# A change to a kernel

A Trainium2 kernel in raw Bass for eight cores. Each change is traced through the code before it is run; then its result is given, and at the end why.

## The inputs

From the reference program:

~~~python
kernel_name = 'mk_prb_d1_jaxref_2048_062567'
def setup_inputs(seed: int = 0):
    np.random.seed(seed)
    _w = jnp.asarray
    def _L0_attn_setup():
        import jax, jax.numpy as jnp
        import numpy as np
        N_HEAD = 16
        RMS_EPS = 1.1920929e-07
        def _rotate_half(u):
            u1 = u[..., ::2]
            u2 = u[..., 1::2]
            return jnp.stack((-u2, u1), axis=-1).reshape(u.shape)
        def _rope_sin_cos(T, D):
            inv_freq = 1.0 / 10000.0 ** (jnp.arange(0, D, 2, dtype=jnp.float32) / D)
            t = jnp.arange(T, dtype=jnp.float32)
            freqs = t[:, None] * inv_freq[None, :]
            sin = jnp.repeat(jnp.sin(freqs), 2, axis=-1)
            cos = jnp.repeat(jnp.cos(freqs), 2, axis=-1)
            return (sin[None, None], cos[None, None])
        def _rms_norm(u):
            return u * jax.lax.rsqrt(jnp.mean(u * u, axis=-1, keepdims=True) + RMS_EPS)
        key = jax.random.key(seed)
        k1, k2, k3 = jax.random.split(key, 3)
        B, T, C = (2, 2048, 2048)
        x = jax.random.normal(k1, (B, T, C), dtype=jnp.float32)
        W_qkv = jax.random.normal(k2, (3 * C, C), dtype=jnp.float32) * 0.02
        W_o = jax.random.normal(k3, (C, C), dtype=jnp.float32) * 0.02
        return {'x': x, 'W_qkv': W_qkv, 'W_o': W_o}
    _L0_attn_in = _L0_attn_setup()
    def _L0_ffn_setup():
        import jax, jax.numpy as jnp
        import numpy as np
        NUM_EXPERTS = 32
        TOP_K = 4
        HIDDEN = 2048
        INTER = 768
        key = jax.random.key(seed)
        k1, k2, k3, k4 = jax.random.split(key, 4)
        hidden_states = jax.random.normal(k1, (4, 512, HIDDEN), dtype=jnp.float32)
        gate = jax.random.normal(k2, (HIDDEN, NUM_EXPERTS), dtype=jnp.float32) * 0.02
        gate_up_proj = jax.random.normal(k3, (NUM_EXPERTS, HIDDEN, 2 * INTER), dtype=jnp.float32) * 0.02
        down_proj = jax.random.normal(k4, (NUM_EXPERTS, INTER, HIDDEN), dtype=jnp.float32) * 0.02
        return {'hidden_states': hidden_states, 'gate': gate, 'gate_up_proj': gate_up_proj, 'down_proj': down_proj}
    _L0_ffn_in = _L0_ffn_setup()
    _d = {
        "L0_attn_x": _L0_attn_in["x"],
        "L0_attn_W_qkv": _L0_attn_in["W_qkv"],
        "L0_attn_W_o": _L0_attn_in["W_o"],
        "L0_ffn_gate": _L0_ffn_in["gate"],
        "L0_ffn_gate_up_proj": _L0_ffn_in["gate_up_proj"],
        "L0_ffn_down_proj": _L0_ffn_in["down_proj"],
    }
    _x0 = _d["L0_attn_x"]
    _d["L0_attn_x"] = jax.random.normal(jax.random.fold_in(jax.random.key(seed), 1), (4, 2048, 2048), dtype=_x0.dtype)
    del _x0
    return _d
~~~

## The kernel

This version passes the check below. Parts that the changes do not touch are left out, as marked.

~~~python
import numpy as np
import ml_dtypes
import concourse.bass as bass
import concourse.mybir as mybir
from concourse.bass_utils import run_bass_kernel_spmd
F32 = mybir.dt.float32
BF16 = mybir.dt.bfloat16
U32 = mybir.dt.uint32
I32 = mybir.dt.int32
AF = mybir.ActivationFunctionType
ALU = mybir.AluOpType
AX = mybir.AxisListType
P = 128
D = 2048
H = 16
HD = 128
TOWN = 1024
TSEQ = 2048
NE = 32
FI = 768
KD = D // P
KF = FI // P
NT = TOWN // P
NTS = TSEQ // P
NB = 2 * NE
NPC = 6
# ... lines 27 to 33 stand in the diff
SB_BASE = 16512
SB_TOP = 229344
def attention_steps():
    out = []
    for p in range(H // 2):
        out += [("V", p, tt) for tt in range(NTS // 2)]
        for h in (2 * p, 2 * p + 1):
            out += [("Q", h, t) for t in range(6)] + [("QP", h, 0), ("QS", h, 0)]
            out += [("S", h, c) for c in range(NSC)] + [("SF", h, 0)]
    return out
def output_steps():
    return [("W", og, tb) for og in range(4) for tb in range(NT)]
def piece_step(b, i):
    return ("GU", b, i) if i < 4 else ("DN", b, i - 4)
def expert_steps():
    out = [("TX", 0, 0)]
    for e in range(NE):
        m, x = 2 * e, 2 * e + 1
        out.append(piece_step(m, 0))
        if e > 0:
            out.append(("DN", m - 1, 1))
        out += [("TX", x, 0), piece_step(m, 1), piece_step(x, 0), piece_step(m, 2), piece_step(x, 1),
                piece_step(m, 3), piece_step(x, 2), ("HT", m, 0), piece_step(m, 4), piece_step(x, 3),
                piece_step(m, 5)]
        if e + 1 < NE:
            out.append(("TX", m + 2, 0))
# ... lines 60 to 78 stand in the diff
        for g in range(2) for i in range(4 * g + 4) for half in range(2)]
ENTS = [en for g in range(2) for en in ENTS if en[0] == g]
NEN = len(ENTS)
GEND = [max(t for t in range(NEN) if ENTS[t][0] == g) for g in range(2)]
MASKED = [en[3] for en in ENTS]
NMASK = sum(MASKED)
def bank_uses():
    m, a, f = {}, {}, {}
    nm, na, nf = 0, [0, 0, 0, 0], [0, 0, 0, 0]
    for i in range(NTS):
        for half in range(2):
            m["LN", i, half] = (nm % 4, nm // 4)
            nm += 1
    for kind, u, v in SCHED:
        keys = {"TX": [("TX", u, 0), ("TX", u, 1)], "GU": [("GU", u, v)], "HT": [("HT", u, 0)],
                "DN": [("DN", u, 2 * v), ("DN", u, 2 * v + 1)]}.get(kind, [])
# ... lines 95 to 106 left out
        elif kind == "W":
            fixed = [(("W", u, v), (u * NT + v) % 4)]
# ... lines 109 to 115 left out
MU, AU, AF_COUNT = bank_uses()
GU_ORDER = [(u, v) for kind, u, v in SCHED if kind == "GU"]
def build_nc():
    nc = bass.Bass("TRN2", target_bir_lowering=False)
    x_d = nc.dram_tensor("x_tiles", [NTS, P, D], F32, kind="ExternalInput")
    watt_d = nc.dram_tensor("watt", [64, P, 2048], F32, kind="ExternalInput")
    gate_d = nc.dram_tensor("gate", [D, 32], F32, kind="ExternalInput")
    wall_d = nc.dram_tensor("wall", [NE * NPC * P, PW], F32, kind="ExternalInput")
    rtc_d = nc.dram_tensor("rtc", [P, 64], F32, kind="ExternalInput")
    tokc_d = nc.dram_tensor("tokc", [P, 128], U32, kind="ExternalInput")
    tab0_d = nc.dram_tensor("tab0", [P * NB, 4], U32, kind="ExternalInput")
    rope_d = nc.dram_tensor("rope", [2, P, TSEQ], BF16, kind="ExternalInput")
    mask_d = nc.dram_tensor("maskm", [2, P, P], BF16, kind="ExternalInput")
    constb_d = nc.dram_tensor("constb", [4, P, P], BF16, kind="ExternalInput")
    fconst_d = nc.dram_tensor("fconst", [P, 8], F32, kind="ExternalInput")
    ao_d = nc.dram_tensor("ao_scr", [H, P, TOWN], BF16)
    xn_d = nc.dram_tensor("xn_scr", [TOWN, D], BF16)
    tab_d = nc.dram_tensor("tab_scr", [P * NB, 4], U32)
    y4_d = [nc.dram_tensor(f"y4_scr{i}", [4 * TOWN, D // 2], F32) for i in range(2)]
    out_d = nc.dram_tensor("out", [NT, P, D], F32, kind="ExternalOutput")
    def at(name, shape, dtype, off):
        esz = {BF16: 2, F32: 4, U32: 4, I32: 4}[dtype]
        nbytes = int(np.prod(shape[1:])) * esz
        assert SB_BASE + off + nbytes <= SB_TOP, (name, off, nbytes)
        return nc.alloc_sbuf_tensor_at(name, shape, dtype, offset=SB_BASE + off)
    xnT = at("xnT", [P, KD * TSEQ], BF16, 0)
    resid = at("resid", [P, NT * D], F32, 0)
    RING = 65536
    ring = [at(f"ring{i}", [P, PW], BF16, RING + i * 12288) for i in range(NR)]
    WR = RING + NR * 12288
    wring = [at(f"wring{i}", [P, 2048], BF16, WR + i * 4096) for i in range(NW)]
    AT = WR + NW * 4096
    vbuf = at("vbuf", [P, NTS * 256], BF16, AT)
    kf = at("kf", [P, TSEQ], BF16, AT + 8192)
    qf = at("qf", [P, TOWN], BF16, AT + 12288)
    q_sb = [at(f"q_sb{i}", [P, 512], BF16, AT + 14336 + i * 1024) for i in range(2)]
    qa = [at(f"qa{i}", [P, 512], F32, AT + 16384 + i * 2048) for i in range(2)]
    attnT = [at(f"attnT{i}", [P, 512], BF16, AT + 16384 + i * 1024) for i in range(4)]
    qb = at("qb", [P, 512], F32, AT + 20480)
    rbln = at("rbln", [P, 512], F32, AT + 22528)
    rstd = at("rstd", [P, 512], BF16, AT + 24576)
    rope = at("rope_sb", [P, 2 * TSEQ], BF16, AT + 25600)
    attn_out = at("attn_out", [P, H * TOWN], BF16, AT)
    C0 = AT + 33792
    atst = [at(f"atst{i}", [P, 512], BF16, C0 + i * 1024) for i in range(2)]
    M0 = C0 + 2048
    xT = [at(f"xT{i}", [P, D], BF16, M0 + i * 4096) for i in range(2)]
    yb = [at(f"yb{i}", [P, D // 2], F32, M0 + 8192 + i * 4096) for i in range(2)]
    xg = at("xg", [P, D], BF16, M0 + 16384)
    hb = [at(f"hb{i}", [P, FI], BF16, M0 + 20480 + i * 1536) for i in range(2)]
# ... lines 166 to 174 stand in the diff
    identb = at("identb", [P, P], BF16, C1)
    permb = at("permb", [P, P], BF16, C1 + 256)
    onesb2d = at("onesb2d", [P, P], BF16, C1 + 512)
    trib = at("trib", [P, P], BF16, C1 + 768)
    maskm = at("maskm_sb", [P, 2 * P], BF16, C1 + 1024)
    tabS = at("tabS", [P, 4 * NB], U32, C1 + 1536)
    widx = at("widx", [P, 6 * 33], U32, C1 + 2560)
    rtc = at("rtc_sb", [P, 64], F32, C1 + 3360)
    fconst = at("fconst_sb", [P, 8], F32, C1 + 3680)
    pay = at("pay", [P, 128], U32, C1 + 3712)
    rowi = at("rowi", [P, 32], U32, C1 + 4224)
    gateb = at("gateb", [P, KD * 32], BF16, C1 + 4352)
    RT = AT + 8192
# ... lines 188 to 214 left out
    sem = lambda n: ES.enter_context(nc.semaphore(n))
    m_full = [sem(f"m_full{i}") for i in range(4)]
    m_free = [sem(f"m_free{i}") for i in range(4)]
    a_full = [sem(f"a_full{i}") for i in range(4)]
    a_free = [sem(f"a_free{i}") for i in range(4)]
    c_const = sem("c_const")
    c_rope = sem("c_rope")
    c_id = sem("c_id")
    c_fc = sem("c_fc")
# ... lines 224 to 230 stand in the diff
    rt_ex = sem("rt_ex")
    rt_m = sem("rt_m")
    rk_pe = sem("rk_pe")
    rt_tab = sem("rt_tab")
    rt_in = sem("rt_in")
    tab_pre = sem("tab_pre")
    tab_sc = sem("tab_sc")
    tab_in = sem("tab_in")
    w_in = [sem(f"w_in{i}") for i in range(NW)]
# ... lines 240 to 250 left out
    res_in = sem("res_in")
    r_in = [sem(f"r_in{i}") for i in range(NR)]
    rx_in = [sem(f"rx_in{i}") for i in range(NR)]
    xg_in = sem("xg_in")
# ... lines 255 to 261 stand in the diff
        return xnT[:, k * TSEQ + c0: k * TSEQ + c0 + n]
    def x_half(half, i):
# ... lines 264 to 269 stand in the diff
        if kind == "W":
            return 48 + 4 * u + v
# ... lines 272 to 277 stand in the diff
        bank, n = MU[key]
        engine.wait_ge(m_free[bank], n + 1)
    def a_filled(engine, *key):
        engine.wait_ge(a_full[AU[key][0]], AF_COUNT[key])
    def a_read(engine, *key):
        bank, n = AU[key]
        engine.wait_ge(a_free[bank], n + 1)
    def pe_ln(tensor, i):
        tensor.wait_ge(ln_out, i + 1)
        for half in range(2):
            bank, n = MU["LN", i, half]
            if n:
# ... lines 290 to 296 stand in the diff
        for half in range(2):
            m_read(tensor, "LN", i, half)
    def pe_logits(tensor):
        tensor.wait_ge(gate_in, 16)
        for tb in range(NT):
            for k in range(KD):
                mm = tensor.matmul(out=PA[3][:, tb * 32:(tb + 1) * 32], lhsT=xcols(k, tb * P, P),
# ... lines 304 to 312 left out
    def pe_v(tensor, p, tt):
        bank, n = AU["V", p, tt]
        w0 = w_piece("V", p, 0)
        if tt == 0:
            for w in (w0, w0 + 1):
                tensor.wait_ge(w_in[w % NW], w_count(w))
        if n:
            tensor.wait_ge(a_free[bank], n)
        for s in range(2):
            for k in range(KD):
                mm = tensor.matmul(out=PA[bank][:, s * 256:(s + 1) * 256],
                                   lhsT=xcols(k, (2 * tt + s) * P, P),
                                   rhs=wring[(w0 + k // 8) % NW][:, (k % 8) * 256:(k % 8 + 1) * 256],
# ... lines 326 to 332 left out
        bank, n = AU["SS", h, t]
# ... lines 334 to 338 left out
    def pe_q(tensor, h, t):
# ... lines 340 to 343 left out
        w = w_piece("Q" if t < 2 else "K", h, 0)
        if t in (0, 2):
            tensor.wait_ge(w_in[w % NW], w_count(w))
        bank, n = AU["Q", h, t]
# ... lines 348 to 350 left out
        for k in range(KD):
            mm = tensor.matmul(out=PA[bank][:], lhsT=wring[w % NW][:, k * HD:(k + 1) * HD],
# ... lines 353 to 384 left out
                          start=True, stop=True, skip_group_check=True).then_inc(a_full[bank], 1)
    def pe_w(tensor, og, tb):
        if (og, tb) == (0, 0):
            tensor.wait_ge(ao_in, 16)
# ... lines 389 to 399 stand in the diff
        tensor.wait_ge(xg_in, 16 * (b + 1))
        for half in range(2):
            bank, n = MU["TX", b, half]
            tensor.wait_ge(m_free[bank], n)
            for k in range(8):
                tr = tensor.transpose(out=PMb[bank][:, k * P:(k + 1) * P],
                                      in_=xg[:, (8 * half + k) * P:(8 * half + k + 1) * P],
                                      identity=identb[:])
            tr.then_inc(m_full[bank], 1)
    def pe_piece_in(tensor, b, i):
        n = NPC * (b // 2) + i
        if b % 2:
            tensor.wait_ge(rx_in[n % NR], 16 * (n // NR + 1))
        else:
            tensor.wait_ge(r_in[n % NR], 16 * (n // NR + 1))
        return ring[n % NR]
    def pe_gu(tensor, b, i):
        buf = pe_piece_in(tensor, b, i)
        if i == 0:
            m_read(tensor, "TX", b, 0)
            m_read(tensor, "TX", b, 1)
        bank, n = MU["GU", b, i]
        tensor.wait_ge(m_free[bank], n)
        for k in range(KD):
            mm = tensor.matmul(out=PM[bank][:, 0:384], lhsT=xT[b % 2][:, k * P:(k + 1) * P],
                               rhs=buf[:, k * 384:(k + 1) * 384], start=(k == 0), stop=(k == KD - 1))
        mm.then_inc(m_full[bank], 1)
    def pe_ht(tensor, b):
        for i in range(4):
            m_read(tensor, "GU", b, i)
        bank, n = MU["HT", b, 0]
        tensor.wait_ge(m_free[bank], n)
        for j in range(KF):
            tr = tensor.transpose(out=PMb[bank][:, j * P:(j + 1) * P], in_=hb[b % 2][:, j * P:(j + 1) * P],
                                  identity=identb[:])
        tr.then_inc(m_full[bank], 1)
    def pe_dn(tensor, b, i):
        buf = pe_piece_in(tensor, b, 4 + i)
        if i == 0:
            m_read(tensor, "HT", b, 0)
        for c in range(2):
            bank, n = MU["DN", b, 2 * i + c]
            tensor.wait_ge(m_free[bank], n)
            for j in range(KF):
                mm = tensor.matmul(out=PM[bank][:], lhsT=hT[:, j * P:(j + 1) * P],
                                   rhs=buf[:, j * 1024 + c * 512: j * 1024 + (c + 1) * 512],
                                   start=(j == 0), stop=(j == KF - 1))
            mm.then_inc(m_full[bank], 1)
    def run_tensor(tensor):
        tensor.wait_ge(c_id, 16)
        for i in range(NTS):
            pe_ln(tensor, i)
            if i == 9:
# ... lines 453 to 459 stand in the diff
        pe_x_ready(tensor, NTS - 1)
        for kind, u, v in SCHED:
            if kind == "V":
# ... lines 463 to 475 left out
            elif kind == "W":
                pe_w(tensor, u, v)
            elif kind == "TX":
# ... lines 479 to 488 left out
    def act_rstd(scalar, h, t):
        bank, n = AU["SS", h, t]
        a_filled(scalar, "SS", h, t)
        scalar.activation(out=rbln[:], in_=PA[bank][:], func=AF.Ln,
                          bias=fconst[:, 1:2], scale=1.0 / HD).then_inc(a_free[bank], 1)
        if 6 * h + t >= 1:
            scalar.wait_ge(qk_out, 6 * h + t)
        if t == 0 and h >= 1:
            a_read(scalar, "AV", h - 1, 1)
        scalar.drain()
        scalar.activation(out=rstd[:], in_=rbln[:], func=AF.Exp, scale=-0.5,
                          bias=(fconst[:, 2:3] if t < 2 else fconst[:, 3:4])).then_inc(ss_rstd, 1)
    def act_q(scalar, h, t):
# ... lines 502 to 505 left out
        bank, n = AU["Q", h, t]
        a_filled(scalar, "Q", h, t)
        scalar.copy(out=q_sb[t % 2][:], in_=PA[bank][:]).then_inc(qk_ev, 1)
    def act_s(scalar, h, c):
        if 2 * c == GEND[0] + 1:
            act_sf(scalar, h, 0)
        for t in (2 * c, 2 * c + 1):
            g, kt, c0, masked = ENTS[t]
            bank, n = AU["SC", h, t]
            a_filled(scalar, "SC", h, t)
# ... lines 516 to 519 left out
    def act_sf(scalar, h, g):
        bank, n = AU["DE", h, g]
# ... lines 522 to 524 left out
        if g == 1:
            a_read(scalar, "AV", h, 0)
        scalar.drain()
        scalar.activation(out=rstd[:], in_=rbln[:], func=AF.Exp, scale=-1.0).then_inc(den_rb, 1)
    def act_gu(scalar, b, i, q):
# ... lines 530 to 535 left out
        scalar.activation(out=s[:], in_=s[:], func=AF.Ln, bias=fconst[:, 4:5])
        scalar.drain()
        scalar.activation(out=s[:], in_=s[:], func=AF.Exp, scale=-1.0).then_inc(silu_act, 1)
    def act_dn(scalar, b, i):
        bank, n = MU["DN", b, 2 * i]
        scalar.wait_ge(m_full[bank], n + 1)
        if b >= 1:
            scalar.wait_ge(y_sc[i], 16 * b)
# ... lines 544 to 556 stand in the diff
                row = lnrow[i % 4]
                scalar.wait_ge(ln_mean, i + 1)
                scalar.activation(out=row[:, 3:4], in_=row[:, 1:2], func=AF.Ln, bias=fconst[:, 0:1])
                scalar.drain()
# ... lines 561 to 582 stand in the diff
        for kind, u, v in SCHED:
            if kind == "V":
                bank, n = AU["V", u, v]
                a_filled(scalar, "V", u, v)
                scalar.copy(out=vbuf[:, v * 512:(v + 1) * 512], in_=PA[bank][:]).then_inc(a_free[bank], 1)
# ... lines 588 to 600 left out
            elif kind == "TX":
                bank, n = MU["TX", u, 1]
                scalar.wait_ge(m_full[bank], n + 1)
                scalar.copy(out=xT[u % 2][:, 8 * P:16 * P], in_=PMb[bank]).then_inc(m_free[bank], 1)
            elif kind == "GU":
                act_gu(scalar, u, v, q)
# ... lines 607 to 612 stand in the diff
        return ap.unsqueeze(2).to_broadcast(shape)
    def outer(ap, shape):
        return ap.unsqueeze(1).to_broadcast(shape)
    def route_top4(vector):
        s832 = [P, 8, 32]
        iota = rtc[:, 0:32]
        vector.wait_ge(rt_pe, 1)
        vector.wait_ge(rt_in, 32)
# ... lines 621 to 627 left out
        for j in range(4):
# ... lines 629 to 633 left out
            vector.scalar_tensor_tensor(out=v3(r_c), in0=v3(r_eq), scalar=-64.0, in1=outer(iota, s832),
                                        op0=ALU.mult, op1=ALU.add)
# ... lines 636 to 640 left out
            vector.scalar_tensor_tensor(out=r_w[:], in0=r_oh[j][:], scalar=-4.0, in1=r_w[:], op0=ALU.mult, op1=ALU.add)
        vector.drain()
        vector.tensor_tensor(out=r_eq[:], in0=r_oh[0][:], in1=r_oh[1][:], op=ALU.add)
        vector.tensor_tensor(out=r_c[:], in0=r_oh[2][:], in1=r_oh[3][:], op=ALU.add)
        vector.memset(r_mc[:, 0:32], 0.0)
        vector.drain()
        vector.tensor_tensor(out=r_m[:], in0=r_eq[:], in1=r_c[:], op=ALU.add)
        for tb in range(NT):
            vector.drain()
            add = vector.tensor_tensor(out=r_mc[:, (tb + 1) * 32:(tb + 2) * 32], in0=r_mc[:, tb * 32:(tb + 1) * 32],
                                       in1=r_m[:, tb * 32:(tb + 1) * 32], op=ALU.add)
        add.then_inc(rt_m, 1)
        vector.tensor_reduce(out=r_s[:], in_=m4, axis=AX.X, op=ALU.add)
# ... lines 654 to 656 left out
        vector.tensor_tensor(out=pay[:].bitcast(F32).rearrange("p (a j f) -> p a j f", j=4, f=4)[:, :, :, 2],
                             in0=m4, in1=inner(r_s[:], [P, 8, 4]), op=ALU.mult)
        vector.tensor_scalar(out=r_e4[:], in0=r_e4[:], scalar1=64.0, scalar2=None, op0=ALU.add)
    def route_places(vector):
# ... lines 661 to 665 left out
        for i in range(1, 8):
            vector.drain()
            vector.scalar_tensor_tensor(out=r_nb[:], in0=r_n[:], scalar=128.0 * i, in1=r_nb[:],
                                        op0=ALU.is_gt, op1=ALU.add)
        vector.drain()
        vector.tensor_scalar(out=r_fl[:, 0:32], in0=r_nb[:], scalar1=1.0, scalar2=None, op0=ALU.is_le)
        vector.tensor_scalar(out=r_fl[:, 32:64], in0=r_nb[:], scalar1=-2.0, scalar2=0.0, op0=ALU.add, op1=ALU.max)
        vector.drain()
        vector.tensor_copy(out=r_sc[0][:], in_=r_fl[:])
        for n in range(5):
            st = 1 << n
# ... lines 677 to 679 left out
            vector.tensor_copy(out=dst[:, :, 0:st], in_=src[:, :, 0:st])
            vector.tensor_tensor(out=dst[:, :, st:32], in0=src[:, :, st:32], in1=src[:, :, 0:32 - st], op=ALU.add)
# ... lines 682 to 691 left out
        vector.tensor_reduce(out=r_xe[:], in_=big, axis=AX.X, op=ALU.add)
# ... lines 693 to 695 left out
        vector.tensor_scalar(out=r_xe[:], in0=r_xe[:], scalar1=float(NPC * P), scalar2=rtc[:, 32:33],
                             op0=ALU.mult, op1=ALU.add)
        vector.drain()
        vector.tensor_scalar(out=r_f[0][:], in0=r_f[0][:], scalar1=-float(FAR), scalar2=float(FAR),
                             op0=ALU.mult, op1=ALU.add)
        vector.drain()
        vector.tensor_tensor(out=r_xe[:], in0=r_xe[:], in1=r_f[0][:], op=ALU.add)
        vector.drain()
        for i in range(NPC):
            vector.tensor_scalar(out=widx[:, i * 33:i * 33 + 32], in0=r_xe[:], scalar1=float(i * P),
                                 scalar2=None, op0=ALU.add)
            vector.tensor_scalar(out=widx[:, i * 33 + 32:i * 33 + 33], in0=rtc[:, 33:34], scalar1=float(i * P),
                                 scalar2=None, op0=ALU.add)
        vector.scalar_tensor_tensor(out=v3(r_v), in0=outer(r_lx[:], s832), scalar=2048.0,
                                    in1=PA[2][:, 0:256].rearrange("p (a b) -> p a b", b=32),
                                    op0=ALU.mult, op1=ALU.add)
        v4 = r_v4[:].rearrange("p (a j) -> p a j", j=4)
        for j in range(4):
# ... lines 714 to 716 left out
            vector.tensor_reduce(out=v4[:, :, j:j + 1], in_=v3(r_c), axis=AX.X, op=ALU.add)
# ... lines 718 to 729 left out
        vector.scalar_tensor_tensor(out=r_f[1][:], in0=r_f[2][:], scalar=-2.0, in1=r_f[1][:], op0=ALU.add, op1=ALU.add)
# ... lines 731 to 734 left out
        vector.tensor_reduce(out=r_f[1][:], in_=big, axis=AX.X, op=ALU.add)
        vector.drain()
        vector.tensor_scalar(out=r_f[1][:], in0=r_f[1][:], scalar1=2.0, scalar2=1.0, op0=ALU.mult, op1=ALU.add)
        vector.scalar_tensor_tensor(out=r_f[2][:], in0=r_e4[:], scalar=2.0, in1=r_f[2][:], op0=ALU.mult, op1=ALU.add)
# ... lines 739 to 744 left out
        vector.tensor_tensor(out=r_f[2][:], in0=r_f[1][:], in1=r_f[2][:], op=ALU.add)
        vector.tensor_copy(out=r_f[0][:], in_=r_i[3][:])
        vector.drain()
        vector.scalar_tensor_tensor(out=rowi[:], in0=r_f[0][:], scalar=float(NB), in1=r_f[2][:],
                                    op0=ALU.mult, op1=ALU.add).then_inc(rt_tab, 1)
    def dve_ln(vector, i):
        if i < NTS:
            row = lnrow[i % 4]
            vector.wait_ge(x_in[i % NX], 16 * (i // NX + 1))
            if i >= 4:
                vector.wait_ge(ln_out, i - 3)
            for c in range(4):
                vector.bn_stats(out=lnst[i % 2][:, 6 * c:6 * c + 6], in_=xstage[i % NX][:, c * 512:(c + 1) * 512])
            vector.drain()
            vector.bn_aggr(out=row[:, 0:2], in_=lnst[i % 2][:])
            vector.drain()
# ... lines 761 to 770 stand in the diff
        vector.drain()
        vector.tensor_tensor(out=qa[t % 2][:], in0=q_sb[t % 2][:], in1=rope[:, tg * 512:(tg + 1) * 512],
                             op=ALU.mult)
    def dve_rot(vector, h, t):
        tg = t if t < 2 else t - 2
        bank, n = AU["Q", h, t]
# ... lines 777 to 793 left out
    def dve_s(vector, h, c):
        for t in (2 * c, 2 * c + 1):
            g, kt, c0, masked = ENTS[t]
            if masked:
                half = kt // NT
                bank, n = AU["SC", h, t]
                vector.wait_ge(a_free[bank], n + 1)
                vector.tensor_mul(out=attnT[t % 4][:, c0:c0 + P], in0=attnT[t % 4][:, c0:c0 + P],
                                  in1=maskm[:, half * P:(half + 1) * P]).then_inc(mk_dve, 1)
    def dve_sf(vector, h, g):
        bank, n = AU["AV", h, g]
# ... lines 805 to 809 left out
    def dve_gate(vector, b, i, q):
        bank, n = MU["GU", b, i]
        vector.wait_ge(m_full[bank], n + 1)
        vector.tensor_scalar(out=gs[q % 2][:], in0=PM[bank][:, 0:192], scalar1=-80.0, scalar2=None,
                             op0=ALU.max).then_inc(gs_dve, 1)
    def dve_hidden(vector, b, i, q):
        bank, n = MU["GU", b, i]
# ... lines 817 to 820 left out
        vector.tensor_tensor(out=hb[b % 2][:, i * 192:(i + 1) * 192], in0=gs[q % 2][:],
                             in1=PM[bank][:, 192:384], op=ALU.mult).then_inc(m_free[bank], 1)
    def dve_dn(vector, b, i):
        bank, n = MU["DN", b, 2 * i + 1]
        vector.wait_ge(m_full[bank], n + 1)
        if b >= 1:
            vector.wait_ge(y_sc[i], 16 * b)
        vector.tensor_scalar(out=yb[i][:, 512:1024], in0=PM[bank][:],
                             scalar1=tabS[:, 4 * b + 2:4 * b + 3].bitcast(F32), scalar2=None,
                             op0=ALU.mult).then_inc(m_free[bank], 1)
# ... lines 831 to 858 stand in the diff
                    dve_hidden(vector, late[1], late[2], q - 1)
                elif late[0] == "QS":
                    dve_norm(vector, late[1], 5)
                else:
                    dve_sf(vector, late[1], late[2])
                late = None
# ... lines 865 to 869 left out
            elif kind == "QS":
                late = (kind, u)
            elif kind == "S":
                dve_s(vector, u, v)
                if 2 * v == GEND[0] + 1:
                    late = ("SF", u, 0)
            elif kind == "SF":
                late = ("SF", u, 1)
            elif kind == "W":
# ... lines 879 to 886 stand in the diff
                vector.tensor_copy(out=xT[u % 2][:, 0:8 * P], in_=PMb[bank]).then_inc(m_free[bank], 1)
            elif kind == "GU":
                dve_gate(vector, u, v, q)
                q += 1
                late = (kind, u, v)
            elif kind == "HT":
                bank, n = MU["HT", u, 0]
                vector.wait_ge(m_full[bank], n + 1)
                vector.tensor_copy(out=hT[:], in_=PMb[bank][:, 0:FI]).then_inc(m_free[bank], 1)
            elif kind == "DN":
                dve_dn(vector, u, v)
    bound = {}
    def load_piece(gpsimd, n):
        e, i = n // NPC, n % NPC
        if e == NE - 1 and i >= 4:
            gpsimd.indirect_dma_start(
                out=ring[n % NR][:], out_offset=None, in_=wall_d[:],
                in_offset=bass.IndirectOffsetOnAxis(ap=widx[:, i * 33 + NE:i * 33 + NE + 1], axis=0),
                bounds_check=bound[NE * NPC * P], oob_is_err=False).then_inc(r_in[n % NR], 16)
        else:
            gpsimd.dma_start(out=ring[n % NR][:],
                             in_=wall_d[n * P:(n + 1) * P, :]).then_inc(r_in[n % NR], 16)
    def load_other(gpsimd, n):
        e, i = n // NPC, n % NPC
        gpsimd.indirect_dma_start(
            out=ring[n % NR][:], out_offset=None, in_=wall_d[:],
            in_offset=bass.IndirectOffsetOnAxis(ap=widx[:, i * 33 + e:i * 33 + e + 1], axis=0),
            bounds_check=bound[NE * NPC * P], oob_is_err=False).then_inc(rx_in[n % NR], 16)
    def load_w(gpsimd, w):
        gpsimd.dma_start(out=wring[w % NW][:], in_=watt_d[w]).then_inc(w_in[w % NW], 16)
    def gather_x(gpsimd, b):
        gpsimd.indirect_dma_start(
            out=xg[:], out_offset=None, in_=xn_d[:],
            in_offset=bass.IndirectOffsetOnAxis(ap=tabS[:, 4 * b:4 * b + 1], axis=0),
            bounds_check=bound[TOWN], oob_is_err=False).then_inc(xg_in, 16)
    def scatter_y(gpsimd, b, i):
        m_read(gpsimd, "DN", b, 2 * i)
        m_read(gpsimd, "DN", b, 2 * i + 1)
        gpsimd.indirect_dma_start(
# ... lines 926 to 954 stand in the diff
            gpsimd.indirect_dma_start(
# ... lines 956 to 969 stand in the diff
            if late is not None and kind not in ("TX", "HT"):
                scatter_y(gpsimd, late[0], late[1])
                late = None
            if kind in ("V", "Q", "W"):
                ended = w_ended(kind, u, v)
# ... lines 975 to 982 stand in the diff
                    gpsimd.wait_ge(m_full[bank], n + 1)
                    gather_x(gpsimd, u + 1)
            elif kind in ("GU", "DN"):
                piece = NPC * (u // 2) + (v if kind == "GU" else 4 + v)
                bank, n = MU[("GU", u, v) if kind == "GU" else ("DN", u, 2 * v + 1)]
                gpsimd.wait_ge(m_full[bank], n + 1)
                if u % 2 == 0:
                    load_other(gpsimd, piece)
                elif piece + NR < NE * NPC:
# ... lines 992 to 1014 stand in the diff
            for g in range(2):
                a_read(sync, "AV", h, g)
                sync.dma_start(out=ao_d[h][:, g * 512:(g + 1) * 512], in_=atst[g][:]).then_inc(at_st[g], 16)
        sync.dma_start(out=resid[:].rearrange("p (tb d) -> p tb d", d=D),
                       in_=x_d[:].rearrange("tb p d -> p tb d")[:, 0:NT, :]).then_inc(res_in, 16)
        sync.wait_ge(at_st[0], 16 * H)
        sync.wait_ge(at_st[1], 16 * H)
        sync.dma_start(out=attn_out[:].rearrange("p (h t) -> p h t", t=TOWN),
# ... lines 1023 to 1045 stand in the diff
            block.tensor(run_tensor)
            block.vector(run_vector)
            block.scalar(run_scalar)
            block.gpsimd(run_gpsimd)
    return nc
def own_rows(c):
    return c // 2, [2 * b + c % 2 for b in range(NT)]
def _host_tables():
# ... lines 1054 to 1057 left out
    for par in (0, 1):
        blocks = [2 * b + par for b in range(NT)] + [2 * b + 1 - par for b in range(NT)]
# ... lines 1060 to 1069 left out
    fconst = np.tile(np.array([[LN_EPS, RMS_EPS, -0.5 * np.log(HD), 0.0, 1.0, 0.0, 0.0, 0.0]],
                              dtype=np.float32), (P, 1))
    return rope, masks, constb, fconst
# ... lines 1073 to 1076 left out
def _attention_pieces(wqkv, wo):
    wT = wqkv.T.reshape(KD, P, 3, H, HD)
    oT = wo.T.reshape(H, P, D)
# ... lines 1080 to 1085 left out
    for og in range(4):
        out += [oT[4 * i:4 * i + 4, :, og * 512:(og + 1) * 512].transpose(1, 0, 2).reshape(P, 2048)
                for i in range(4)]
    return np.ascontiguousarray(np.stack(out))
def _route_tables():
    rtc = np.zeros((P, 64), dtype=np.float32)
    rtc[:, 0:32] = np.arange(32)
    rtc[:, 32] = np.arange(P)
    rtc[:, 33] = (NE - 1) * NPC * P + np.arange(P)
    t = (np.arange(NT)[None, :, None] * P + np.arange(P)[:, None, None]) * np.ones((1, 1, 4), dtype=np.int64)
    tokc = np.zeros((P, NT, 4, 4), dtype=np.uint32)
    tokc[..., 0] = t
    tokc[..., 1] = 4 * t + np.arange(4)
    tab0 = np.zeros((P * NB, 4), dtype=np.uint32)
    tab0[:, 0:2] = FAR
    return rtc, tokc.reshape(P, 128), tab0
def make_in_maps(L0_attn_x, L0_attn_W_qkv, L0_attn_W_o, L0_ffn_gate,
# ... lines 1103 to 1108 left out
    rtc, tokc, tab0 = _route_tables()
    rope, masks, constb, fconst = _host_tables()
# ... lines 1111 to 1132 left out
~~~

## The check

Each version is built for the chip and then run in the instruction-level simulator with its race detector on. The run must end, and the outputs must be finite and agree with the reference within bounds. A version can fail by a data race, a semaphore race, a deadlock, NaN or inf, wrong values, a read of memory that it has not written, or a refusal by the build. The simulator fills memory that was never written with NaN and refuses most reads of bytes that still belong to an earlier tile.

## Change 1, to the kernel above

~~~diff
--- before.py
+++ after.py
@@ -27,7 +27,7 @@
 PW = 6144
 NR = 5
 NW = 4
-NX = 9
+NX = 7
 FAR = 1 << 20
 LN_EPS = 1e-5
 RMS_EPS = 1.1920929e-07
@@ -60,19 +60,22 @@
         out += [("HT", x, 0), piece_step(x, 4)]
     return out + [("DN", NB - 1, 1)]
 LEAD = 16
-SPARE = 8
+SPARE = 14
 def schedule():
-    att, exp = attention_steps(), expert_steps()
-    slots = [i for i, st in enumerate(exp) if st[0] != "TX"][:-SPARE]
+    att, exp, wo = attention_steps(), expert_steps(), output_steps()
+    every = [i for i, st in enumerate(exp) if st[0] != "TX"]
+    slots, ends = every[:-SPARE], every[-NT:]
     out, pos = list(att[:LEAD]), LEAD
     for i, st in enumerate(exp):
         out.append(st)
-        if st[0] != "TX" and i <= slots[-1]:
+        if i in slots:
             upto = LEAD + -(-(slots.index(i) + 1) * (len(att) - LEAD) // len(slots))
             out += att[pos:upto]
             pos = upto
+        if i in ends:
+            out.append(wo[ends.index(i)])
     assert pos == len(att)
-    return out + output_steps()
+    return out + wo[NT:]
 NSC = 12
 SCHED = schedule()
 ENTS = [(g, half * NT + i, max(0, (i - 4 * g) * P), i >= 4 * g)
@@ -166,9 +169,12 @@
     hT = at("hT", [P, FI], BF16, M0 + 23552)
     gs = [at(f"gs{i}", [P, 192], F32, M0 + 25088 + i * 768) for i in range(2)]
     sl = [at(f"sl{i}", [P, 192], F32, M0 + 26624 + i * 768) for i in range(2)]
-    y4b = [at(f"y4b{i}", [P, 2 * D], F32, RING + i * 16384 if i < 3 else M0) for i in range(4)]
-    xstage = [at(f"xstage{i}", [P, D], F32, RING + i * 8192 if i < 7 else M0 + (i - 7) * 8192) for i in range(NX)]
-    xn_tmp = [at("xn_tmp0", [P, D], BF16, M0 + 16384), at("xn_tmp1", [P, D], BF16, M0 + 20480)]
+    y4b = [at(f"y4b{i}", [P, 2 * D], F32, off) for i, off in enumerate((RING, RING + 16384, M0))]
+    wend = [at(f"wend{i}", [P, 2048], BF16, RING + 32768 + i * 4096) for i in range(7)]
+    xstage = [at(f"xstage{i}", [P, D], F32, off) for i, off in enumerate(
+        (M0, M0 + 8192, AT, AT + 25600, RING + 36864, RING + 45056, RING + 53248))]
+    xn_tmp = [at(f"xn_tmp{i}", [P, D], BF16, off) for i, off in enumerate(
+        (M0 + 16384, M0 + 20480, WR + 8192, WR + 12288))]
     lnst = [at(f"lnst{i}", [P, 24], F32, C0 + i * 96) for i in range(2)]
     lnrow = [at(f"lnrow{i}", [P, 8], F32, C0 + 256 + i * 32) for i in range(4)]
     C1 = M0 + 28160
@@ -224,7 +230,7 @@
     x_in = [sem(f"x_in{i}") for i in range(NX)]
     ln_mean = sem("ln_mean")
     ln_out = sem("ln_out")
-    xs_st = [sem("xs_st0"), sem("xs_st1")]
+    xs_st = [sem(f"xs_st{i}") for i in range(4)]
     gate_in = sem("gate_in")
     rt_pe = sem("rt_pe")
     rt_sub = sem("rt_sub")
@@ -255,7 +261,8 @@
     gs_dve = sem("gs_dve")
     silu_act = sem("silu_act")
     y_sc = [sem("y_sc0"), sem("y_sc1")]
-    y4_in = [sem(f"y4_in{i}") for i in range(4)]
+    y4_in = [sem(f"y4_in{i}") for i in range(3)]
+    we_in = [sem(f"we_in{i}") for i in range(7)]
     cmb_dve = sem("cmb_dve")
     out_st = sem("out_st")
     def xcols(k, c0, n):
@@ -264,6 +271,8 @@
         return xnT[:].rearrange("p (k t) -> p k t", t=TSEQ)[:, 8 * half:8 * half + 8, i * P:(i + 1) * P]
     def half_in(bank):
         return PMb[bank].rearrange("p (k t) -> p k t", t=P)
+    def ln_evac_act(i, half):
+        return i >= NT or (half == 1 and i % 2 == 1)
     def w_piece(kind, u, v):
         if kind == "V":
             return 6 * u + v
@@ -272,6 +281,10 @@
         return 6 * (u // 2) + 2 + 2 * (u % 2) + (kind == "K")
     def w_count(w):
         return 16 * (w // NW + 1)
+    def wo_buffer(j):
+        if j % 11 < 4:
+            return wring[j % 11], w_in[j % 11], w_count(48 + j % 11 + 4 * (j // 11))
+        return wend[j % 11 - 4], we_in[j % 11 - 4], 16 * (j // 11 + 1)
     def mask_count(h, t):
         return h * NMASK + sum(MASKED[:t + 1])
     def m_read(engine, *key):
@@ -290,7 +303,7 @@
                 tensor.wait_ge(m_free[bank], n)
             for k in range(8):
                 tr = tensor.transpose(out=PMb[bank][:, k * P:(k + 1) * P],
-                                      in_=xn_tmp[i % 2][:, (8 * half + k) * P:(8 * half + k + 1) * P],
+                                      in_=xn_tmp[i % 4][:, (8 * half + k) * P:(8 * half + k + 1) * P],
                                       identity=identb[:])
             tr.then_inc(m_full[bank], 1)
     def pe_x_ready(tensor, i):
@@ -389,11 +402,11 @@
         bank, n = AU["W", og, tb]
         tensor.wait_ge(a_free[bank], n)
         for c in range(H):
-            w = w_piece("W", og, c // 4)
+            buf, landed, count = wo_buffer(4 * og + c // 4)
             if tb == 0 and c % 4 == 0:
-                tensor.wait_ge(w_in[w % NW], w_count(w))
+                tensor.wait_ge(landed, count)
             mm = tensor.matmul(out=PA[bank][:], lhsT=attn_out[:, c * TOWN + tb * P: c * TOWN + (tb + 1) * P],
-                               rhs=wring[w % NW][:, (c % 4) * 512:(c % 4 + 1) * 512],
+                               rhs=buf[:, (c % 4) * 512:(c % 4 + 1) * 512],
                                start=(c == 0), stop=(c == H - 1))
         mm.then_inc(a_full[bank], 1)
     def pe_tx(tensor, b):
@@ -453,7 +466,7 @@
                 pe_x_ready(tensor, 6)
                 pe_x_ready(tensor, 7)
                 pe_logits(tensor)
-            if i == 12:
+            if i == 11:
                 tensor.wait_ge(c_const, 16 * 4)
                 pe_ranks(tensor)
         pe_x_ready(tensor, NTS - 2)
@@ -544,13 +557,14 @@
         scalar.activation(out=yb[i][:, 0:512], in_=PM[bank][:], func=AF.Copy,
                           scale=tabS[:, 4 * b + 2:4 * b + 3].bitcast(F32)).then_inc(m_free[bank], 1)
     def run_scalar(scalar):
-        scalar.dma_start(out=identb[:], in_=constb_d[0]).then_inc(c_id, 16)
-        scalar.dma_start(out=fconst[:], in_=fconst_d[:]).then_inc(c_fc, 16)
         scalar.dma_start(out=trib[:], in_=constb_d[3]).then_inc(c_const, 16)
         scalar.dma_start(out=onesb2d[:], in_=constb_d[2]).then_inc(c_const, 16)
         scalar.dma_start(out=permb[:], in_=constb_d[1]).then_inc(c_const, 16)
         scalar.dma_start(out=maskm[:].rearrange("p (j t) -> p j t", t=P),
                          in_=mask_d[:].rearrange("j p t -> p j t")).then_inc(c_const, 16)
+        scalar.dma_start(out=rtc[:], in_=rtc_d[:]).then_inc(rt_in, 16)
+        scalar.dma_start(out=pay[:], in_=tokc_d[:]).then_inc(rt_in, 16)
+        scalar.dma_start(out=tab_d[:], in_=tab0_d[:]).then_inc(tab_pre, 16)
         scalar.wait_ge(c_fc, 16)
         for i in range(NTS + 1):
             if i < NTS:
@@ -561,22 +575,26 @@
                 scalar.activation(out=row[:, 3:4], in_=row[:, 3:4], func=AF.Exp, scale=-0.5)
                 scalar.drain()
                 scalar.activation(out=row[:, 4:5], in_=row[:, 2:3], func=AF.Copy, scale=row[:, 3:4])
-                if i >= 2:
-                    bank, n = MU["LN", i - 2, 1]
+                if i >= 4:
+                    bank, n = MU["LN", i - 4, 1]
                     scalar.wait_ge(m_full[bank], n + 1)
-                    if i - 2 < NT:
-                        scalar.wait_ge(xs_st[i % 2], 16 * ((i - 2) // 2 + 1))
+                    if i - 4 < NT:
+                        scalar.wait_ge(xs_st[i % 4], 16 * ((i - 4) // 4 + 1))
                 scalar.drain()
-                scalar.activation(out=xn_tmp[i % 2][:], in_=xstage[i % NX][:], func=AF.Identity,
+                scalar.activation(out=xn_tmp[i % 4][:], in_=xstage[i % NX][:], func=AF.Identity,
                                   bias=row[:, 4:5], scale=row[:, 3:4]).then_inc(ln_out, 1)
+                if i < NT:
+                    scalar.wait_ge(ln_out, i + 1)
+                    scalar.dma_start(out=xn_d[i * P:(i + 1) * P, :], in_=xn_tmp[i % 4][:]).then_inc(xs_st[i % 4], 16)
                 if i == NTS - 2:
                     scalar.dma_start(out=rope[:, 0:TSEQ], in_=rope_d[0]).then_inc(c_rope, 16)
                     scalar.dma_start(out=rope[:, TSEQ:2 * TSEQ], in_=rope_d[1]).then_inc(c_rope, 16)
-            if i >= 1 and (i - 1) % 2:
-                bank, n = MU["LN", i - 1, 1]
-                scalar.wait_ge(m_full[bank], n + 1)
-                scalar.copy(out=x_half(1, i - 1), in_=half_in(bank)).then_inc(m_free[bank], 1)
-            if i == 12:
+            for half in range(2):
+                if i >= 1 and ln_evac_act(i - 1, half):
+                    bank, n = MU["LN", i - 1, half]
+                    scalar.wait_ge(m_full[bank], n + 1)
+                    scalar.copy(out=x_half(half, i - 1), in_=half_in(bank)).then_inc(m_free[bank], 1)
+            if i == 11:
                 scalar.wait_ge(rt_sub, 1)
                 scalar.activation(out=r_w[:], in_=r_w[:], func=AF.Exp).then_inc(rt_ex, 1)
         q = 0
@@ -607,6 +625,14 @@
                 q += 1
             elif kind == "DN":
                 act_dn(scalar, u, v)
+        for s in range(2 * NT):
+            half, tb = s // NT, s % NT
+            scalar.wait_ge(cmb_dve, s + 1)
+            a_read(scalar, "W", 2 * half, tb)
+            a_read(scalar, "W", 2 * half + 1, tb)
+            scalar.dma_start(out=out_d[tb][:, half * 1024:(half + 1) * 1024],
+                             in_=resid[:, tb * D + half * 1024:tb * D + (half + 1) * 1024]).then_inc(out_st, 16)
+        scalar.wait_ge(out_st, 16 * 2 * NT)
     def v3(t, n=32):
         return t[:].rearrange("p (a b) -> p a b", b=n)
     def inner(ap, shape):
@@ -761,10 +787,11 @@
             vector.tensor_scalar(out=row[:, 2:3], in0=row[:, 0:1], scalar1=-1.0, scalar2=None,
                                  op0=ALU.mult).then_inc(ln_mean, 1)
         if i >= 2:
-            for half in range(2 - (i - 2) % 2):
-                bank, n = MU["LN", i - 2, half]
-                vector.wait_ge(m_full[bank], n + 1)
-                vector.tensor_copy(out=x_half(half, i - 2), in_=half_in(bank)).then_inc(m_free[bank], 1)
+            for half in range(2):
+                if not ln_evac_act(i - 2, half):
+                    bank, n = MU["LN", i - 2, half]
+                    vector.wait_ge(m_full[bank], n + 1)
+                    vector.tensor_copy(out=x_half(half, i - 2), in_=half_in(bank)).then_inc(m_free[bank], 1)
     def dve_cos(vector, h, t):
         tg = t if t < 2 else t - 2
         vector.wait_ge(qk_ev, 6 * h + t + 1)
@@ -831,28 +858,28 @@
     def dve_w(vector, og, tb):
         bank, n = AU["W", og, tb]
         a_filled(vector, "W", og, tb)
+        vector.drain()
         cols = slice(tb * D + og * 512, tb * D + og * 512 + 512)
         vector.tensor_tensor(out=resid[:, cols], in0=resid[:, cols], in1=PA[bank][:],
                              op=ALU.add).then_inc(a_free[bank], 1)
     def dve_sum(vector, s):
         half, tb = s // NT, s % NT
-        vector.wait_ge(y4_in[s % 4], 16 * (s // 4 + 1))
+        vector.wait_ge(y4_in[s % 3], 16 * (s // 3 + 1))
         cols = slice(tb * D + half * 1024, tb * D + half * 1024 + 1024)
         for j in range(4):
             vector.drain()
             add = vector.tensor_tensor(out=resid[:, cols], in0=resid[:, cols],
-                                       in1=y4b[s % 4][:, j * 1024:(j + 1) * 1024], op=ALU.add)
+                                       in1=y4b[s % 3][:, j * 1024:(j + 1) * 1024], op=ALU.add)
         add.then_inc(cmb_dve, 1)
     def run_vector(vector):
-        for i in range(13):
+        for i in range(12):
             dve_ln(vector, i)
         route_top4(vector)
-        dve_ln(vector, 13)
+        for i in range(12, NTS):
+            dve_ln(vector, i)
         route_places(vector)
-        for i in range(14, NTS + 2):
-            dve_ln(vector, i)
         vector.wait_ge(c_rope, 32)
-        q, late = 0, None
+        q, late, sums = 0, None, 0
         for kind, u, v in SCHED:
             if late is not None:
                 if late[0] == "GU":
@@ -879,8 +906,11 @@
                 if (u, v) == (0, 0):
                     vector.wait_ge(res_in, 16)
                 dve_w(vector, u, v)
-                if u % 2:
-                    dve_sum(vector, (u // 2) * NT + v)
+                if u > 0:
+                    upto = (u * NT + v + 1 - NT) * 2 // 3
+                    for s in range(sums, upto):
+                        dve_sum(vector, s)
+                    sums = upto
             elif kind == "TX":
                 bank, n = MU["TX", u, 0]
                 vector.wait_ge(m_full[bank], n + 1)
@@ -926,29 +956,29 @@
             out=y4_d[i][:], out_offset=bass.IndirectOffsetOnAxis(ap=tabS[:, 4 * b + 1:4 * b + 2], axis=0),
             in_=yb[i][:], in_offset=None,
             bounds_check=bound[4 * TOWN], oob_is_err=False).then_inc(y_sc[i], 16)
+    def load_wo(gpsimd, j):
+        buf, landed, count = wo_buffer(j)
+        gpsimd.dma_start(out=buf[:], in_=watt_d[48 + j]).then_inc(landed, 16)
     def w_ended(kind, u, v):
         if kind == "V" and v == NTS // 2 - 1:
             return [w_piece("V", u, 0), w_piece("V", u, 1)]
         if kind == "Q" and v in (1, 5):
             return [w_piece("Q" if v == 1 else "K", u, 0)]
-        if kind == "W" and v == NT - 1:
-            return [w_piece("W", u, i) for i in range(4)]
         return []
     def run_gpsimd(gpsimd):
         for rows in (TOWN, 4 * TOWN, P * NB, NE * NPC * P):
             bound[rows] = gpsimd.to_reg(rows - 1)
         gpsimd.dma_start(out=gateb[:].rearrange("p (k o) -> p k o", o=32),
                          in_=gate_d[:].rearrange("(k p) o -> p k o", p=P)).then_inc(gate_in, 16)
-        gpsimd.wait_ge(x_in[12 - NX], 16 * 2)
+        gpsimd.wait_ge(x_in[7 % NX], 16 * 2)
         load_w(gpsimd, 0)
         load_w(gpsimd, 1)
-        gpsimd.wait_ge(x_in[15 - NX], 16 * 2)
-        for n, tiles in enumerate((11, 12, 14, 15)):
-            gpsimd.wait_ge(ln_out, tiles)
+        for n in range(3):
             load_piece(gpsimd, n)
-            if n == 1:
-                load_w(gpsimd, 2)
-                load_w(gpsimd, 3)
+        gpsimd.wait_ge(ln_out, 13)
+        load_piece(gpsimd, 3)
+        gpsimd.wait_ge(ln_out, 14)
+        load_piece(gpsimd, 4)
         gpsimd.wait_ge(tab_pre, 16)
         gpsimd.wait_ge(rt_tab, 1)
         for m in range(32):
@@ -956,14 +986,14 @@
                 out=tab_d[:], out_offset=bass.IndirectOffsetOnAxis(ap=rowi[:, m:m + 1], axis=0),
                 in_=pay[:, 4 * m:4 * m + 4], in_offset=None,
                 bounds_check=bound[P * NB], oob_is_err=False).then_inc(tab_sc, 16)
-        gpsimd.wait_ge(ln_out, NTS)
-        load_piece(gpsimd, NR - 1)
+        for half in range(2):
+            bank, n = MU["LN", NTS - 1, half]
+            gpsimd.wait_ge(m_full[bank], n + 1)
+        load_w(gpsimd, 2)
+        load_w(gpsimd, 3)
         gpsimd.wait_ge(tab_in, 16)
-        gpsimd.wait_ge(xs_st[0], 16 * (NT // 2))
-        gpsimd.wait_ge(xs_st[1], 16 * (NT // 2))
-        for half in range(2):
-            bank, n = MU["LN", NTS - 2, half]
-            gpsimd.wait_ge(m_full[bank], n + 1)
+        for i in range(4):
+            gpsimd.wait_ge(xs_st[i], 16 * (NT // 4))
         gather_x(gpsimd, 0)
         late = None
         for kind, u, v in SCHED:
@@ -975,8 +1005,11 @@
                 if ended:
                     a_filled(gpsimd, kind, u, v)
                 for w in ended:
-                    if w + NW < 64:
-                        load_w(gpsimd, w + NW)
+                    load_w(gpsimd, w + NW)
+                if kind == "W" and v == NT - 1 and u < 2:
+                    a_filled(gpsimd, kind, u, v)
+                    for j in range(4 * u + 11, min(4 * u + 15, 16)):
+                        load_wo(gpsimd, j)
             elif kind == "TX":
                 bank, n = MU["TX", u, 1]
                 if u + 1 < NB:
@@ -992,23 +1025,18 @@
                     load_piece(gpsimd, piece + NR)
                 if kind == "DN":
                     late = (u, v)
+                if (kind, u, v) == ("DN", NB - 2, 1):
+                    for j in range(4, 11):
+                        load_wo(gpsimd, j)
         if late is not None:
             scatter_y(gpsimd, late[0], late[1])
-    def store_half(sync, s):
-        half, tb = s // NT, s % NT
-        sync.dma_start(out=out_d[tb][:, half * 1024:(half + 1) * 1024],
-                       in_=resid[:, tb * D + half * 1024:tb * D + (half + 1) * 1024]).then_inc(out_st, 16)
     def run_sync(sync):
-        for i in range(NX):
-            sync.dma_start(out=xstage[i][:], in_=x_d[i]).then_inc(x_in[i], 16)
-        sync.dma_start(out=tab_d[:], in_=tab0_d[:]).then_inc(tab_pre, 16)
-        sync.dma_start(out=rtc[:], in_=rtc_d[:]).then_inc(rt_in, 16)
-        sync.dma_start(out=pay[:], in_=tokc_d[:]).then_inc(rt_in, 16)
-        for i in range(NT):
-            sync.wait_ge(ln_out, i + 1)
-            if i + NX < NTS:
-                sync.dma_start(out=xstage[i][:], in_=x_d[i + NX]).then_inc(x_in[i], 16)
-            sync.dma_start(out=xn_d[i * P:(i + 1) * P, :], in_=xn_tmp[i % 2][:]).then_inc(xs_st[i % 2], 16)
+        sync.dma_start(out=fconst[:], in_=fconst_d[:]).then_inc(c_fc, 16)
+        sync.dma_start(out=identb[:], in_=constb_d[0]).then_inc(c_id, 16)
+        for i in range(NTS):
+            if i >= NX:
+                sync.wait_ge(ln_out, i - NX + 1)
+            sync.dma_start(out=xstage[i % NX][:], in_=x_d[i]).then_inc(x_in[i % NX], 16)
         sync.wait_ge(tab_sc, 16 * 32)
         sync.dma_start(out=tabS[:], in_=tab_d[:].rearrange("(p b) f -> p (b f)", p=P)).then_inc(tab_in, 16)
         for h in range(H):
@@ -1023,23 +1051,16 @@
                        in_=ao_d[:].rearrange("h p t -> p h t")).then_inc(ao_in, 16)
         bank, n = MU["DN", NB - 1, 3]
         sync.wait_ge(m_full[bank], n + 1)
+        sync.wait_ge(y_sc[0], 16 * NB)
         for s in range(2 * NT):
             half, tb = s // NT, s % NT
-            if s == 0:
-                sync.wait_ge(y_sc[0], 16 * NB)
-            if s == 3:
+            if s == 2:
                 sync.wait_ge(y_sc[1], 16 * NB)
-            if s >= 4:
-                sync.wait_ge(cmb_dve, s - 3)
-            sync.dma_start(out=y4b[s % 4][:],
+            if s >= 3:
+                sync.wait_ge(cmb_dve, s - 2)
+            sync.dma_start(out=y4b[s % 3][:],
                            in_=y4_d[half][:].rearrange("(n p j) f -> n p (j f)", p=P, j=4)[tb]
-                           ).then_inc(y4_in[s % 4], 16)
-            if s >= 4:
-                store_half(sync, s - 4)
-        for s in range(2 * NT - 4, 2 * NT):
-            sync.wait_ge(cmb_dve, s + 1)
-            store_half(sync, s)
-        sync.wait_ge(out_st, 16 * 2 * NT)
+                           ).then_inc(y4_in[s % 3], 16)
     with ES:
         with nc.Block() as block:
             block.sync(run_sync)
~~~

### Trace

1. Hunks in diff order.
   - `NX` goes 9 to 7.
   - `SPARE` goes 8 to 14, and W og 0 is interleaved with the last eight non-TX expert steps.
   - `y4b` has 3 slots; `wend` (7 slots), `xstage` and `xn_tmp` (4 slots) get new addresses.
   - `xs_st` becomes 4 semaphores, `y4_in` 3, and `we_in` is new (7).
   - `ln_evac_act` and `wo_buffer` are added.
   - `pe_ln` indexes `xn_tmp[i % 4]`, `pe_w` uses `wo_buffer`, and ranks move to i == 11.
   - Scalar takes constant loads, the xn stores, all LN evacuations for i >= 8, and the output stores.
   - Vector evacuates less, `dve_w` gains a drain, sums are paced by `upto`, and `route_places` moves behind `dve_ln(15)`.
   - GpSimd load waits change, `load_wo` is added, and sync loads x through 7 slots.

2. Addresses: RING = 65536, WR = 126976, AT = 143360, C0 = 177152, M0 = 179200. `xstage` 0 and 1 fill M0..M0+16384. Slot 2 is AT..AT+8192, slot 3 is AT+25600..AT+33792, and slots 4 to 6 are RING+36864..61440. `xn_tmp` 2 and 3 are exactly wring 2 and 3. RT scratch starts at AT+8192, between slots 2 and 3. Its offsets are in left-out lines, so its end cannot be formed.

3. Are `xstage` slots refilled early? Tile 7 waits `ln_out` 1, tile 14 waits 8, tile 15 waits 9. Each is the previous tenant's normalise, which itself follows bn_stats through `ln_mean`. `x_in` counts reach 16, 32, 48 with one load in flight per slot. This closes.

4. Do ring loads overwrite staging? Ring 3 is RING+36864..49152, slots 4 and 5, last tiles 11 and 12; `ln_out` 13 covers both. Ring 4 reaches into slots 5 and 6, last tile 13; `ln_out` 14 covers it. Rings 0 to 2 end at 36864, clear of staging. Rope lands on slot 3 (tiles 3, 10) at i = 14, after scalar waited m_full of LN 10. Closed.

5. `xn_tmp` reuse: at i = 4 scalar waits the LN 0 transpose and `xs_st[0]` 16; at i = 11 it waits LN 7 and `xs_st[3]` 32. The xn store waits `ln_out` i+1 before its DMA. `load_w` 2 and 3 wait both LN 15 halves; the Trainium skill's TensorE page states that matmuls complete in program order, so tile 14 is done too. Closed.

6. Can the LN prologue deadlock at i = 11? Vector needs `rt_pe`, which PE gives at i = 9 after tiles 6 and 7 are evacuated by `dve_ln(8)`, `dve_ln(9)` and scalar i = 8. Scalar's exp follows `rt_sub`, and `route_top4` precedes `dve_ln(12)`. PE ranks need `rt_m` from that same `route_top4`. No cycle shows.

7. The tail schedule. W(0,0) follows GU(63,2); att steps ended several non-TX steps earlier. After DN(62,1) only pieces 190 (slot 0) and 191 (slot 1) are still read. `wend` starts at RING+32768, in slots 2 to 4, whose last readers GU(63,1..3) precede DN(62,1) on PE. This closes.

8. `wo_buffer`: j = 0..3 uses wring with counts 13, filled by `load_w` 48..51 behind w = 44..47. j = 11..14 has count 14, loaded after W(0,7). j = 15 is `wend[0]` at 32, loaded after W(1,7), the last reader of j = 4. Counts agree.

9. The sums: u = 1 gives upto 0, 1, 2, ...; u = 3, v = 7 gives 24*2//3 = 16, all of them. Load s >= 3 waits `cmb_dve` s-2, the release of slot s%3. `y4b[2]` on xT and yb waits both `y_sc` totals. The store of s = 8 waits W(2,0) and W(3,0) as well as `cmb_dve` 9. The new drain stands before `dve_w` reads what a sum wrote. No fault there.

10. What ordered the end of routing before the diff? `route_places` stood before `dve_ln(14)` to `dve_ln(17)`, which produced `ln_mean` 15 and 16 and evacuated tiles 12 to 15 (both halves of tile 14). PE's `pe_x_ready(tensor, NTS - 1)` and scalar's loop therefore finished only after `route_places`.

11. After the diff, `for i in range(12, NTS): dve_ln(vector, i)` comes first and `route_places(vector)` afterwards. With `return i >= NT or ...`, tiles 8 to 15 are all evacuated by scalar. Thus `m_free` for LN 14 and 15 says nothing about `route_places`. PE enters `SCHED` after those waits, and `w_in` 0 and 1 were loaded before GpSimd's `rt_tab` wait.

12. Which early steps are then free of routing? TX 0 needs `xg_in`, `tab_in`, `tab_sc` and `rt_tab`, so it is ordered. LEAD = 16 puts V(0,0..7) and Q(0,0..5) ahead of TX 0. Vector's part of Q comes after `route_places`, but V and the first Q copies run on PE and scalar alone: `if n: tensor.wait_ge(a_free[bank], n)` is no wait at a bank's first use.

13. Does memory meet there? `vbuf` is AT..AT+8192, below RT, so V copies are clear of scratch. `q_sb` is AT+14336..16384, that is RT+6144..8192. `act_q` for t = 0 and 1 writes it with `scalar.copy(out=q_sb[t % 2][:]...)`. Routing scratch holds at least `r_eq`, `r_c`, `r_w`, `r_v` and four `r_oh`. At 256 elements each, the fp32 ones are 1024 bytes, so more than 6144 bytes of RT is very likely occupied, and `route_places` still uses many of these. The printed lines give no edge from vector to that scalar copy; lines 502 to 505 are left out.

14. PSUM on the same path: `route_places` reads `in1=PA[2][:, 0:256]`. If a V or early Q step uses bank 2 first, PE writes that bank with no wait on the read. Bank choices for V and Q are left out. The Trainium skill's PSUM page says two engines in one bank and quadrant at once raise a collision.

15. Weighing: staging, rings, W tail and output counts close. The riskiest change is the move of `route_places` beyond the LN evacuations, which removes the only printed edge before the first attention steps reuse the scratch bytes and possibly PA[2]. A left-out wait in `act_q` or `pe_v` could still supply it. The forecast is an unordered access between vector's routing and scalar or PE.

Verdict before the run: it fails with a data race (chance of passing: 35 in 100).

### Result

The version passed the check.

## Why change 1 passed

A near version failed with a data race:

~~~text
RaceCondition: Single-core race (core 0)
READ(resid_44) without proper synchronization with prior op WRITE(resid_44) which is DVE instruction #1991, but this READ is only synchronized with DVE instructions through #1990.
Prior Instruction I-20736 : DVE TensorTensor out=[dt.float32@resid_44_set+7168:[[16384, 128], [1, 1024]]] in=[dt.float32@resid_44_set+7168:[[16384, 128], [1, 1024]], dt.float32@y4b2_86_set+3072:[[4096, 128], [1, 1024]]] op=AluOpType.add  update:S[cmb_dve]++1
[cut]
~~~

From that version to this one:

~~~diff
--- before.py
+++ after.py
@@ -859,4 +859,5 @@
         bank, n = AU["W", og, tb]
         a_filled(vector, "W", og, tb)
+        vector.drain()
         cols = slice(tb * D + og * 512, tb * D + og * 512 + 512)
         vector.tensor_tensor(out=resid[:, cols], in0=resid[:, cols], in1=PA[bank][:],
~~~

The easiest break is in the sums: s = 8 to 13 now run before the last `W` add of their columns, the one with og 3. `upto = (u * NT + v + 1 - NT) * 2 // 3` gives 12 at W(3,1), so `dve_sum` runs s = 11 (half 1, tb 3, columns 7168 to 8191, slot 2). At W(3,2) it is again 12, so no sum and none of its drains follow. `dve_w(3, 3)` then reads and writes columns 7680 to 8191.

The near version's message fits exactly: its write is at `resid_44_set+7168`, 1024 wide, with `y4b2` at +3072, the j = 3 add of s = 11. The reader is cut off, but the printed code leaves only `dve_w(3, 3)`: the store of s = 11 waits on `cmb_dve`, and the one added line stands in `dve_w`. The drain inside `dve_sum` stands before that add, hence "only through #1990". `a_filled` waits on TensorE, and vector never waits on `cmb_dve`. The added `vector.drain()` orders #1991 before the read.

The rule comes from the message, and the Trainium skill's VectorE page agrees that queue order alone does not make a same-engine read-after-write safe. That page also measured one intervening Vector operation as enough; `dve_w(3, 2)` intervenes here, and the detector did not accept it. The chip was not run. In the earlier kernel a sum came only after both `W` adds of its columns, so no `W` followed it there.

The trace in hindsight. Step 13 went wrong: "The printed lines give no edge from vector to that scalar copy". They do. `w_piece("Q", 0, 0)` is 2, and `pe_q` at t = 0 waits `w_in[2]`. The change moves `load_w(gpsimd, 2)` behind `gpsimd.wait_ge(rt_tab, 1)`, and the last instruction of `route_places` increments `rt_tab`. `act_q` copies only after `a_filled`, so `q_sb` is written after the routing. Step 11 checked only `w_in` 0 and 1, and step 5 met `load_w` 2 without carrying its wait forward. So step 12's claim that the first Q copies run free of routing is also false. Step 14's early Q step waits on the same load, and step 15's "the only printed edge" is false for the same reason.

Only the V steps escape that chain. They write `vbuf`, below RT; their banks against `PA[2]` are not printed, and the passing run reported no conflict. Step 9 rightly closed the sums on the drain, but never found the pairs that need it: s = 11, 12 and 13 against `dve_w(3, 3)`, `dve_w(3, 4)` and `dve_w(3, 5)`.

To carry over. When a change runs partial sums ahead of other adds into the same columns on VectorE, compute the pacing formula trip by trip and find each later add that meets a sum with no drain between. When a phase moves later, follow the weight loads' waits as well before calling its order lost.
